# A change to a kernel

A Trainium2 kernel in raw Bass. Each change is traced through the code before it is run; then its result is given, and at the end why.

## The inputs

From the reference program:

~~~python
kernel_name = 'mk_flamingo_gated_d1_seqx_r2_4c112f'
~~~

The reference program's inputs, by name, type and shape:

~~~text
x: float32 [8, 224, 512]
ctx_1024: float32 [8, 750, 512]
g_xattn: float32 [1]
g_ffn: float32 [1]
L0_xattn_Wq: float32 [512, 512]
L0_xattn_Wk: float32 [512, 512]
L0_xattn_Wv: float32 [512, 512]
L0_xattn_Wo: float32 [512, 512]
L0_xattn_bo: float32 [512]
L0_ffn_gate_w: float32 [8, 512]
L0_ffn_gate_b: float32 [8]
L0_ffn_rms_w: float32 [8]
L0_ffn_w1: float32 [8, 512, 1024]
L0_ffn_b1: float32 [8, 1024]
L0_ffn_w2: float32 [8, 1024, 512]
L0_ffn_b2: float32 [8, 512]
~~~

## The kernel

This version passes the check below. Parts that the changes do not touch are left out, as marked.

~~~python
from contextlib import ExitStack
import concourse.bass as bass
from concourse import mybir
ALU = mybir.AluOpType
ACT = mybir.ActivationFunctionType
F32 = mybir.dt.float32
F32R = mybir.dt.float32r
AX = mybir.AxisListType
P = 128
B, NQ, D = 8, 224, 512
NK = 750
H, DH = 8, 64
G = 4
KC = D // P
QT = NQ // 2
KT = NK // 6
NKT = NK // KT
SK = NK // 3
HALVES = [(0, 376), (376, NK)]
N = B * NQ
NE, HID = 8, 1024
HT = HID // P
TT = N // P
CHUNKS = [(0, 4), (4, 4), (8, 3), (11, 3)]
LN_EPS = 1e-5
RMS_EPS = 1.1920928955078125e-07
TEMPERATURE = 0.5
NORM_EPS = 1e-6
def number(item, b):
    kind, db = item[0], item[1]
    n = b + db
    if kind == "C":
        return n * NKT + (item[2] + 1)
    if kind in ("X", "O", "Y"):
        return n * 2 + (item[2] + 1)
    if kind == "K":
        return n * 8 + (item[2] * 4 + item[3] * 2 + item[4] + 1)
    if kind == "Q":
        return n * 4 + (item[2] * 2 + item[3] + 1)
    if kind == "V":
        return n * 12 + (item[2] * 6 + item[3] + 1)
    if kind == "T":
        return n * 24 + (item[2] * 3 + item[3] + 1)
    if kind == "S" or kind == "R":
        return n * 16 + (item[2] * 2 + item[3] + 1)
    assert kind == "P"
    return n * 8 + (item[2] + 1)
def pair_number(b, pair):
    return b * 4 + (pair + 1)
BANKED = "CXKQVTOY"
FILL = [
    [[("K", 0, 1, 0, 0)], [("Q", 0, 1, 0)], [("K", 0, 1, 0, 1)], [("O", -1, 0)]],
    [[("O", -1, 1)], [("V", 0, 1, 0)], [("V", 0, 1, 1)], [("V", 0, 1, 2)]],
    [[("Y", -1, 0)], [("V", 0, 1, 3)], [("V", 0, 1, 4)], [("Y", -1, 1)]],
    [[("K", 0, 1, 1, 0)], [("Q", 0, 1, 1)], [("K", 0, 1, 1, 1)], [("V", 0, 1, 5)]],
    [[("C", 1, 0), ("C", 1, 1)], [("C", 1, 2)], [("C", 1, 3)], [("X", 1, 0)]],
    [[("K", 1, 0, 0, 0)], [("C", 1, 4)], [("X", 1, 1)], [("C", 1, 5), ("V", 1, 0, 0)]],
    [[("K", 1, 0, 0, 1)], [("Q", 1, 0, 0)], [("V", 1, 0, 1)], [("V", 1, 0, 2), ("V", 1, 0, 3)]],
    [[("K", 1, 0, 1, 0)], [("K", 1, 0, 1, 1)], [("Q", 1, 0, 1)], [("V", 1, 0, 4), ("V", 1, 0, 5)]],
]
def body_plan(first, last):
    plan = []
    for h in range(H):
        fill = [[i for i in f if not (first and i[1] < 0) and not (last and i[1] > 0)] for f in FILL[h]]
        nxt = (0, h + 1) if h < H - 1 else (1, 0)
        if not (last and nxt[0]):
            plan += [("S", *nxt, 0), ("S", *nxt, 1)]
        plan += fill[0]
        if not (last and nxt[0]):
            plan += [("R", *nxt, 0)]
        plan += [("T", 0, h, 0)] + fill[1]
        if not (last and nxt[0]):
            plan += [("R", *nxt, 1)]
        plan += [("T", 0, h, 1)] + fill[2] + [("T", 0, h, 2)] + fill[3] + [("P", 0, h)]
        plan += [("END", 0, h)]
    return plan
HEAD_PLAN = ([("C", 0, t) for t in range(3)] + [("X", 0, 0)] + [("C", 0, t) for t in range(3, 6)] + [("X", 0, 1)]
             + [("K", 0, 0, 0, 0), ("K", 0, 0, 0, 1), ("Q", 0, 0, 0), ("S", 0, 0, 0), ("S", 0, 0, 1),
                ("K", 0, 0, 1, 0), ("R", 0, 0, 0), ("K", 0, 0, 1, 1), ("R", 0, 0, 1), ("Q", 0, 0, 1)]
             + [("V", 0, 0, t) for t in range(6)])
TAIL_PLAN = [("O", 0, 0), ("O", 0, 1), ("Y", 0, 0), ("Y", 0, 1)]
def banks(plan, before):
    def in_turn(items):
        items = [i for i in items if i[0] in BANKED]
        return [((n - len(items)) % 3, i) for n, i in enumerate(items)]
    last = {bank: item for bank, item in in_turn(before)}
    out = {}
    for bank, item in in_turn(plan):
        out[item] = (bank, last.get(bank))
        last[bank] = item
    return out
def shifted(plan, d):
    return [(i[0], i[1] + d, *i[2:]) for i in plan]
def alone(eng, waits_passed):
    eng.sem_inc(waits_passed, 1)
def flamingo_kernel(nc, x, ctx, g_xattn, g_ffn, Wq, Wk, Wv, Wo, bo, gate_w, gate_b, rms_w, w1, b1, w2, b2, out,
                    x2_scratch, xt_scratch):
    FIRST, MIDDLE, LAST = body_plan(True, False), body_plan(False, False), body_plan(False, True)
    bank_of = {
        "head": banks(HEAD_PLAN, []),
        "first": banks(FIRST, HEAD_PLAN),
        "middle": banks(MIDDLE, shifted(MIDDLE, -1)),
        "last": banks(LAST, shifted(MIDDLE, -1)),
        "tail": banks(TAIL_PLAN, LAST),
# ... lines 105 to 107 left out
    with ExitStack() as st:
        def sem(name):
            return st.enter_context(nc.semaphore(name))
        def alloc(stack, name, shape, dt=F32):
            return stack.enter_context(nc.sbuf_tensor(name, shape, dt))
# ... lines 113 to 115 left out
        ps = [st.enter_context(nc.psum_tensor(f"bank{i}", [P, 512], F32)) for i in range(3)]
        ps_scores = [st.enter_context(nc.psum_tensor(f"scores{i}", [P, 4, 256], F32)) for i in range(2)]
        ps_pv = st.enter_context(nc.psum_tensor("pv_bank", [P, 512], F32))
        with ExitStack() as att:
            def a(name, shape, dt=F32):
                return alloc(att, name, shape, dt)
# ... lines 122 to 173 left out
        in_psum = {k: sem(f"{k}_in_psum") for k in "CXKQVTOYSP"}
        hi_out = {k: sem(f"{k}_hi_out") for k in "CXKQVTY"}
        lo_out = {k: sem(f"{k}_lo_out") for k in "CXKQVTOY"}
# ... lines 177 to 182 left out
        x_loaded = [sem(f"x_loaded{i}") for i in range(2)]
# ... lines 184 to 187 left out
        pv_swapped, pv_summed, att_hi, att_lo = sem("pv_swapped"), sem("pv_summed"), sem("att_hi"), sem("att_lo")
# ... lines 189 to 203 left out
        passed = {k: sem(f"{k}_waits_passed") for k in ("sp", "act", "dve", "pool")}
        block = st.enter_context(nc.Block())
        def batches(eng, run):
            run("first", FIRST, 0)
            with eng.Fori(1, B - 1) as b:
                run("middle", MIDDLE, b)
            run("last", LAST, B - 1)
        @block.sync
        def _(sp):
            def load_ctx(b, t):
                if isinstance(b, int) and b == 0:
                    if t >= 2:
                        sp.wait_ge(in_psum["C"], t - 1)
                else:
                    sp.wait_ge(in_psum["C"], b * NKT + (t - 1))
                    alone(sp, passed["sp"])
                sp.dma_start(ctx_raw[0:KT, t % 2, :], ctx[b, t * KT:(t + 1) * KT, :]).then_inc(ctx_loaded[t % 2], 16)
            def load_w(i, w):
                sp.dma_start(w_raw[:, i], w.rearrange("(c p) n -> p c n", p=P)).then_inc(w_loaded[i], 16)
            def load_x(b, qt):
                sp.dma_start(xa[0:QT, qt, :], x[b, qt * QT:(qt + 1) * QT, :]).then_inc(x_loaded[qt], 16)
            def load_xres(b, qt):
                sp.dma_start(xres[0:QT, qt, :], x[b, qt * QT:(qt + 1) * QT, :]).then_inc(xres_loaded[qt], 16)
            def store_x2(b, qt):
                sp.wait_ge(lo_out["O"], number(("O", 0, qt), b))
                alone(sp, passed["sp"])
                sp.dma_start(x2_scratch[b, qt * QT:(qt + 1) * QT, :], xres[0:QT, qt, :]).then_inc(x2_stored[qt], 16)
            def store_yT(b, qt):
                sp.wait_ge(lo_out["Y"], number(("Y", 0, qt), b))
                alone(sp, passed["sp"])
                for part in range(2):
                    sp.dma_start(xt_scratch[part, :, :, b, qt * QT:(qt + 1) * QT],
                                 yT[:, part].bitcast(F32)).then_inc(yT_stored, 16)
            def load_xres_next(b):
                for qt in range(2):
                    sp.wait_ge(x2_stored[qt], b * 16)
                    alone(sp, passed["sp"])
                    sp.wait_ge(ln_out, b * 4 + (qt + 1))
                    alone(sp, passed["sp"])
                    load_xres(b, qt)
# ... lines 244 to 248 left out
            for qt in range(2):
                load_x(0, qt)
            for t in range(2, NKT):
                load_ctx(0, t)
            load_w(1, Wq)
            load_w(2, Wv)
            load_w(3, Wo)
            sp.dma_start(bo_t[:, :], bo.partition_broadcast(P)).then_inc(bo_loaded, 16)
            def batch(name, plan, b):
                if name == "first":
                    sp.wait_ge(w_hi, 4)
                    sp.wait_ge(w_lo, 4)
                    for qt in range(2):
                        load_xres(b, qt)
                else:
                    store_x2(b - 1, 0)
                    store_x2(b - 1, 1)
                    load_xres_next(b)
                    store_yT(b - 1, 0)
                    store_yT(b - 1, 1)
                if name != "last":
                    for qt in range(2):
                        if name != "first":
                            sp.wait_ge(in_psum["Y"], number(("Y", -1, qt), b))
                            alone(sp, passed["sp"])
                        sp.wait_ge(in_psum["X"], number(("X", 0, qt), b))
                        alone(sp, passed["sp"])
                        load_x(b + 1, qt)
                    for t in range(NKT):
                        load_ctx(b + 1, t)
            batches(sp, batch)
            def load_piece(e, which, j, n):
                if not (isinstance(n, int) and n < 2):
                    sp.wait_ge(piece_split, n - 1)
                    alone(sp, passed["sp"])
                if which == 1:
                    src = w1[e, j * P:(j + 1) * P, :]
                    dst = w_stage[:, j % 2, :]
                else:
                    src = w2[e, 2 * j * P:(2 * j + 2) * P, :].rearrange("(c p) n -> p c n", p=P)
                    dst = w_stage[:, j % 2, :].rearrange("p (c n) -> p c n", c=2)
                sp.dma_start(dst, src).then_inc(stage_loaded[j % 2], 16)
            def load_xT(c):
                t0, nt = CHUNKS[c]
                tokens = slice(t0 * P, (t0 + nt) * P)
                for part in range(2):
                    sp.dma_start(xT[:, part, :, tokens].bitcast(F32),
                                 xt_scratch.rearrange("s p c b q -> s p c (b q)")[part, :, :, tokens]
                                 ).then_inc(xT_loaded[c], 16)
            sp.wait_ge(in_psum["V"], number(("V", 0, 1, 5), B - 1))
            sp.wait_ge(in_psum["Q"], number(("Q", 0, 1, 1), B - 1))
            sp.wait_ge(in_psum["P"], number(("P", 0, G - 1), B - 1))
            load_piece(0, 1, 0, 0)
            load_piece(0, 1, 1, 1)
# ... lines 303 to 305 left out
            load_piece(0, 1, 2, 2)
            load_piece(0, 1, 3, 3)
            for qt in range(2):
                store_x2(B - 1, qt)
            for qt in range(2):
                store_yT(B - 1, qt)
            sp.wait_ge(att_lo, pair_number(B - 1, 3))
            for qt in range(2):
                sp.wait_ge(x2_stored[qt], B * 16)
            sp.wait_ge(yT_stored, B * 64)
            sp.dma_start(b1_rows, b1.rearrange("e (t p) -> (e t) p", p=P)).then_inc(small_loaded, 16)
            sp.dma_start(gate_rows, gate_w).then_inc(small_loaded, 16)
            sp.dma_start(b2_rows, b2).then_inc(small_loaded, 16)
# ... lines 319 to 344 left out
        def _(pe):
            def three(bank, parts, first=True, last=True):
                n, total = 0, 3 * len(parts)
                for s, m in parts:
                    for i, j in ((0, 0), (0, 1), (1, 0)):
                        mm = pe.matmul(bank, s[i], m[j], start=first and n == 0, stop=last and n == total - 1)
                        n += 1
                return mm
            def transposes(bank, tile, rows, cols):
                for c in range(KC):
                    t = pe.transpose(bank[:, c * rows:(c + 1) * rows], tile[0:rows, c * cols:(c + 1) * cols],
                                     ident[0:rows, 0:rows])
                return t
            def make(item, b, bank_table):
                kind = item[0]
                n = number(item, b) if kind not in ("END",) else None
                if kind in BANKED:
                    i, before = bank_table[item]
                    bank = ps[i]
                    if before is not None:
                        pe.wait_ge(lo_out[before[0]], number(before, b))
                db = item[1]
                if kind == "C":
                    t = item[2]
                    pe.wait_ge(ctx_loaded[t % 2], (b + db) * 48 + 16 * (t // 2 + 1))
                    last = transposes(bank, ctx_raw[:, t % 2, :], KT, P)
                elif kind == "X":
                    pe.wait_ge(ln_out, n_ln(0, b + db, item[2]))
                    last = transposes(bank, xa[:, item[2], :], QT, P)
                elif kind == "Y":
                    pe.wait_ge(ln_out, n_ln(1, b + db, item[2]))
                    last = transposes(bank, xa[:, item[2], :], QT, P)
                elif kind == "K":
                    _, _, g, p, half = item
                    k0, k1 = HALVES[half]
                    pe.wait_ge(lo_out["C"], number(("C", db, (k1 - 1) // KT), b))
                    cols = slice((2 * g + p) * P, (2 * g + p + 1) * P)
                    keys = slice(k0, k1)
                    last = three(bank[:, 0:k1 - k0], [([wk[:, s, c, cols] for s in range(2)],
                                                    [ctxT[:, s, c, keys] for s in range(2)]) for c in range(KC)])
                elif kind == "Q":
                    _, _, g, p = item
                    pe.wait_ge(lo_out["X"], number(("X", db, 1), b))
                    cols = slice((2 * g + p) * P, (2 * g + p + 1) * P)
                    last = three(bank[:, 0:NQ], [([wq[:, s, c, cols] for s in range(2)],
                                                  [xnT[:, s, c, :] for s in range(2)]) for c in range(KC)])
                elif kind == "V":
                    _, _, g, t = item
                    pe.wait_ge(lo_out["C"], number(("C", db, t), b))
                    keys = slice(t * KT, (t + 1) * KT)
                    cols = slice(g * G * DH, (g + 1) * G * DH)
                    last = three(bank[0:KT, 0:G * DH], [([ctxT[:, s, c, keys] for s in range(2)],
                                                         [wv[:, s, c, cols] for s in range(2)]) for c in range(KC)])
                elif kind == "S":
                    _, _, h, qt = item
                    g, hh = h // G, h % G
                    pe.wait_ge(lo_out["K"], number(("K", db, g, hh // 2, 1), b))
                    pe.wait_ge(lo_out["Q"], number(("Q", db, g, hh // 2), b))
                    if not (isinstance(b, int) and n <= 2):
                        pe.wait_ge(exp_out, n - 2)
# ... lines 405 to 409 left out
                elif kind == "T":
                    _, _, h, k = item
                    pe.wait_ge(probs_scaled, number(("R", db, h, 1), b))
                    for kt in range(2 * k, 2 * k + 2):
                        for qt in range(2):
# ... lines 415 to 418 left out
                elif kind == "P":
                    h = item[2]
                    g, hh = h // G, h % G
                    odd = h % 2
                    pe.wait_ge(lo_out["V"], number(("V", db, g, NKT - 1), b))
                    if not (isinstance(b, int) and b == 0 and h < 2):
                        pe.wait_ge(pv_summed, b * 4 + h // 2)
                    for kt in range(NKT):
                        if kt % 2 == 0:
                            pe.wait_ge(lo_out["T"], number(("T", 0, h, kt // 2), b))
                        v = vst[g][0:KT, kt, hh // 2, 2 * odd:2 * odd + 2, :].rearrange("p s d -> p (s d)")
                        for s in range(2):
                            last = pe.matmul(ps_pv[:, odd * NQ:(odd + 1) * NQ], v,
                                             probsT[0:KT, s, kt // 2, (kt % 2) * NQ:(kt % 2 + 1) * NQ],
                                             start=kt == 0 and s == 0, stop=kt == NKT - 1 and s == 1)
                elif kind == "O":
                    qt = item[2]
                    pe.wait_ge(att_lo, pair_number(b + db, 3))
                    rows = slice(qt * QT, (qt + 1) * QT)
                    last = three(bank[0:QT, :], [([attT[:, s, c, rows] for s in range(2)],
                                                  [wo[:, s, c, :] for s in range(2)]) for c in range(KC)])
                else:
                    return
                last.then_inc(in_psum[kind], 1)
            pe.wait_ge(consts_set, 3)
            waited_w = set()
            for item in HEAD_PLAN:
                w = {"K": 0, "Q": 1, "V": 2}.get(item[0])
                if w is not None and w not in waited_w:
                    waited_w.add(w)
                    pe.wait_ge(w_lo, w + 1)
                make(item, 0, bank_of["head"])
            pe.wait_ge(w_lo, 4)
            def batch(name, plan, b):
                for item in plan:
                    if item[0] != "R":
                        make_or_skip(item, b, bank_of[name])
            def make_or_skip(item, b, table):
                if item[0] != "END":
                    make(item, b, table)
            batches(pe, batch)
            for item in TAIL_PLAN:
                make(item, B - 1, bank_of["tail"])
            pe.wait_ge(small_loaded, 48)
            pe.wait_ge(consts_set, 4)
            pe.wait_ge(lo_out["Y"], number(("Y", 0, 1), B - 1))
            pe.wait_ge(lo_out["O"], number(("O", 0, 1), B - 1))
            pe.transpose(ps[0][:, 0:NE * HT], b1_rows, ident[0:NE * HT, 0:NE * HT]).then_inc(small_psum, 1)
            for c in range(KC):
# ... lines 468 to 471 left out
            def ffn_in(e, c):
                t0, nt = CHUNKS[c]
                pe.wait_ge(piece_split, e * 8 + 4)
                for t in range(HT):
                    k = c * HT + t
                    if k >= 4:
                        pe.wait_ge(h_act, e * (4 * HT) + (k - 3))
                    three(hb[t % 4][:, 0:nt * P],
                          [([w1s[:, s, kc, t * P:(t + 1) * P] for s in range(2)],
                            [xT[:, s, kc, t0 * P:(t0 + nt) * P] for s in range(2)]) for kc in range(KC)]
                          ).then_inc(h_psum, 1)
            def ffn_out(e, c):
                t0, nt = CHUNKS[c]
                for t in range(nt):
# ... lines 486 to 496 left out
                    mm.then_inc(y_psum, 1)
            def expert(e, extra=None):
                for c in range(len(CHUNKS)):
                    ffn_in(e, c)
                    ffn_out(e, c)
# ... lines 502 to 524 left out
        def _(dve):
            def split_w(i, w):
                dve.wait_ge(w_hi, i + 1)
                dve.tensor_tensor(w[:, 1], w_raw[:, i], w[:, 0].bitcast(F32), ALU.subtract).then_inc(w_lo, 1)
            def lnorm_stats(which, b, src, slot):
                n = n_ln(which, b, slot % 2)
                dve.bn_stats(stats[0:QT, slot, :], src).then_inc(ln_step, 1)
                dve.wait_ge(ln_step, n * 2 - 1)
                alone(dve, passed["dve"])
                dve.bn_aggr(mean_var[0:QT, slot, :], stats[0:QT, slot, :]).then_inc(ln_step, 1)
                dve.wait_ge(ln_step, n * 2)
                dve.tensor_scalar(rstd[0:QT, slot:slot + 1], mean_var[0:QT, slot, 1:2], LN_EPS, None,
                                  ALU.add).then_inc(ln_var, 1)
            def lnorm_apply(which, b, src, dst, slot):
                dve.wait_ge(ln_rstd, n_ln(which, b, slot % 2))
                dve.tensor_scalar(dst, src, mean_var[0:QT, slot, 0:1], rstd[0:QT, slot:slot + 1],
                                  ALU.subtract, ALU.mult).then_inc(ln_out, 1)
            def load_norm_x(b, qt):
                dve.wait_ge(x_loaded[qt], b * 16 + 16)
                lnorm_stats(0, b, xa[0:QT, qt, :], qt)
                lnorm_apply(0, b, xa[0:QT, qt, :], xa[0:QT, qt, :], qt)
            def sub(out, a_, b_):
                return dve.tensor_tensor(out, a_, b_.bitcast(F32), ALU.subtract)
            def drain(item, b, bank_table):
                kind, db = item[0], item[1]
                if kind in ("R", "END", "P", "S", "O"):
                    return special(item, b, bank_table)
                bank = ps[bank_table[item][0]]
                n = number(item, b)
                dve.wait_ge(hi_out[kind], n)
                if kind == "C":
                    t = item[2]
                    cols = slice(t * KT, (t + 1) * KT)
                    last = sub(ctxT[:, 1, :, cols], bank[:, 0:KC * KT].rearrange("p (c k) -> p c k", c=KC),
                               ctxT[:, 0, :, cols])
                elif kind == "X":
                    cols = slice(item[2] * QT, (item[2] + 1) * QT)
                    last = sub(xnT[:, 1, :, cols], bank[:, 0:KC * QT].rearrange("p (c k) -> p c k", c=KC),
                               xnT[:, 0, :, cols])
                elif kind == "Y":
                    last = sub(yT[:, 1], bank[:, 0:KC * QT].rearrange("p (c k) -> p c k", c=KC), yT[:, 0])
                elif kind == "K":
                    _, _, g, p, half = item
                    keys = slice(*HALVES[half])
                    n = keys.stop - keys.start
                    sub(kst[g][64:128, 2 * p, keys], bank[0:64, 0:n], kst[g][0:64, 2 * p, keys])
                    last = sub(kst[g][0:64, 2 * p + 1, keys], bank[64:128, 0:n], kst[g][64:128, 2 * p + 1, keys])
                elif kind == "Q":
                    _, _, g, p = item
                    for odd in range(2):
                        src = slice(64 * odd, 64 * odd + 64)
                        for to in range(2):
                            last = dve.scalar_tensor_tensor(
                                qst[g][64 * to:64 * to + 64, 1, 2 * p + odd, :], bank[src, 0:NQ], DH ** -0.5,
                                qst[g][src, 0, 2 * p + odd, :].bitcast(F32), ALU.mult, ALU.subtract)
                elif kind == "V":
                    _, _, g, t = item
                    last = sub(vst[g][0:KT, t, :, 1:3, :],
                               bank[0:KT, 0:G * DH].rearrange("p (a s d) -> p a s d", a=2, s=2),
                               vst[g][0:KT, t, :, 0::3, :])
                elif kind == "T":
                    k = item[3]
                    last = sub(probsT[0:KT, 1, k, :], bank[0:KT, 0:2 * NQ], probsT[0:KT, 0, k, :])
                last.then_inc(lo_out[kind], 1)
            def special(item, b, bank_table):
                kind, db = item[0], item[1]
                if kind == "S":
                    _, _, h, qt = item
                    i = (h % 2) * 2 + qt
                    dve.wait_ge(in_psum["S"], number(item, b))
                    dve.tensor_reduce(neg_max[0:QT, i:i + 1], ps_scores[qt][0:QT, 0:3, 0:SK], AX.XY, ALU.max,
                                      negate=True).then_inc(max_out, 1)
                elif kind == "R":
                    _, _, h, qt = item
                    i = (h % 2) * 2 + qt
                    dve.wait_ge(exp_out, number(item, b))
                    dve.reciprocal(row_inv[0:QT, i:i + 1], row_sum[0:QT, i:i + 1]).then_inc(inv_out, 1)
                elif kind == "P" and item[2] % 2:
                    pair = pair_number(b, item[2] // 2)
                    dve.wait_ge(pv_swapped, pair)
                    if not (isinstance(b, int) and b == 0 and item[2] == 1):
                        dve.wait_ge(att_lo, pair - 1)
                    for odd in range(2):
                        rows = slice(64 * odd, 64 * odd + 64)
                        last = dve.tensor_tensor(att_sum[rows, :], ps_pv[rows, odd * NQ:(odd + 1) * NQ],
                                                 att_tmp[rows, :], ALU.add)
                    last.then_inc(pv_summed, 1)
                elif kind == "O":
                    qt = item[2]
                    n = number(item, b)
                    dve.wait_ge(in_psum["O"], n)
                    dve.wait_ge(xres_biased, n)
                    dve.scalar_tensor_tensor(xres[0:QT, qt, :], ps[bank_table[item][0]][0:QT, :], tanh_g[0:QT, 0:1],
                                             xres[0:QT, qt, :], ALU.mult, ALU.add).then_inc(lo_out["O"], 1)
                    dve.wait_ge(lo_out["O"], n)
                    lnorm_stats(1, b + db, xres[0:QT, qt, :], 2 + qt)
                    lnorm_apply(1, b + db, xres[0:QT, qt, :], xa[0:QT, qt, :], 2 + qt)
            dve.wait_ge(consts_set, 3)
            for qt in range(2):
                load_norm_x(0, qt)
            todo = [wk, wq, wv, wo]
            k = 0
            for item in HEAD_PLAN:
                if item in (("K", 0, 0, 0, 0), ("Q", 0, 0, 0), ("V", 0, 0, 0)):
                    pass
                if item in (("X", 0, 0), ("X", 0, 1), ("K", 0, 0, 0, 1), ("K", 0, 0, 1, 1)):
                    split_w(k, todo[k])
                    k += 1
                drain(item, 0, bank_of["head"])
            dve.wait_ge(bo_loaded, 16)
            dve.wait_ge(tanh_done, 1)
            dve.tensor_scalar(bo_t[:, :], bo_t[:, :], tanh_g[:, 0:1], None, ALU.mult).then_inc(bo_scaled, 1)
            def split_piece(e, which, j, n):
                dve.wait_ge(stage_loaded[j % 2], e * 64 + (16 * (j // 2 + 1) + 32 * (which - 1)))
                if which == 1:
                    dst = [w1s[:, s, j, :] for s in range(2)]
                else:
                    dst = [w2s[:, s, 2 * j:2 * j + 2, :].rearrange("p c n -> p (c n)") for s in range(2)]
                dve.tensor_copy(dst[0], w_stage[:, j % 2, :]).then_inc(piece_hi, 1)
                dve.wait_ge(piece_hi, n + 1)
                sub(dst[1], w_stage[:, j % 2, :], dst[0]).then_inc(piece_split, 1)
            def batch(name, plan, b):
                for item in plan:
                    drain(item, b, bank_of[name])
                    if item[0] == "END" and item[2] in (3, 4) and name != "last":
                        load_norm_x(b + 1, item[2] - 3)
                    if item[0] == "END" and item[2] >= 4 and name == "last":
                        split_piece(0, 1, item[2] - 4, item[2] - 4)
            batches(dve, batch)
            for item in TAIL_PLAN:
                drain(item, B - 1, bank_of["tail"])
            dve.memset(gate_st[:, :, :].bitcast(F32), 0.0).then_inc(small_out, 1)
            dve.wait_ge(small_psum, 1)
            dve.tensor_copy(b1T[:, :], ps[0][:, 0:NE * HT]).then_inc(small_out, 1)
# ... lines 659 to 665 left out
            def hidden(e, c, with_w2):
                t0, nt = CHUNKS[c]
                for t in range(HT):
                    k = c * HT + t
                    dve.wait_ge(h_act, e * (4 * HT) + (k + 1))
                    sub(hs[:, 1, t, 0:nt * P], h_full[:, t % 2, 0:nt * P], hs[:, 0, t, 0:nt * P]).then_inc(h_split, 1)
                    if with_w2 and t % 2 == 0:
                        split_piece(e, 2, t // 2, e * 8 + (4 + t // 2))
            def add_up(e, k):
                dve.wait_ge(y_psum, e * TT + (k + 1))
                dve.tensor_tensor(acc[:, k, :], ps[k % 2][:, :], acc[:, k, :], ALU.add).then_inc(y_added, 1)
# ... lines 677 to 691 left out
            def chain(ins):
                ins.then_inc(gate_step, 1)
                step[0] += 1
                dve.wait_ge(gate_step, step[0])
# ... lines 696 to 732 left out
        @block.scalar
        def _(act):
            def copy(dst, src, scale=1.0):
                return act.activation(dst, src, ACT.Copy, scale=scale)
            def hi(item, b, bank_table):
                kind, db = item[0], item[1]
                if kind in ("R", "END", "O"):
                    return
                n = number(item, b)
                if kind == "S":
                    _, _, h, qt = item
                    i = (h % 2) * 2 + qt
                    act.wait_ge(max_out, n)
                    if not (isinstance(b, int) and n <= 4):
                        act.wait_ge(in_psum["T"], number(("T", db, h, 2), b) - 6)
                        act.wait_ge(inv_out, n - 4)
                    act.activation(probs[0:QT, i, :].rearrange("p (a k) -> p a k", a=3),
                                   ps_scores[qt][0:QT, 0:3, 0:SK], ACT.Exp, bias=neg_max[0:QT, i:i + 1],
                                   accum_out=row_sum[0:QT, i:i + 1]).then_inc(exp_out, 1)
                    return
                if kind == "P":
                    if item[2] % 2:
                        pair = pair_number(b, item[2] // 2)
                        act.wait_ge(in_psum["P"], n)
                        if not (isinstance(b, int) and b == 0 and item[2] == 1):
                            act.wait_ge(pv_summed, pair - 1)
                        copy(att_tmp[0:64, :], ps_pv[64:128, 0:NQ])
                        copy(att_tmp[64:128, :], ps_pv[0:64, NQ:2 * NQ]).then_inc(pv_swapped, 1)
                    return
                bank = ps[bank_table[item][0]]
                act.wait_ge(in_psum[kind], n)
                if kind == "C":
                    t = item[2]
                    if db:
                        act.wait_ge(in_psum["K"], number(("K", 0, 1, 1, 1), b))
                        act.wait_ge(in_psum["V"], number(("V", 0, 1, 5), b))
                    last = copy(ctxT[:, 0, :, t * KT:(t + 1) * KT],
                                bank[:, 0:KC * KT].rearrange("p (c k) -> p c k", c=KC))
                elif kind == "X":
                    if db:
                        act.wait_ge(in_psum["Q"], number(("Q", 0, 1, 1), b))
                    cols = slice(item[2] * QT, (item[2] + 1) * QT)
                    last = copy(xnT[:, 0, :, cols], bank[:, 0:KC * QT].rearrange("p (c k) -> p c k", c=KC))
                elif kind == "Y":
                    if item[2] == 1:
                        act.wait_ge(yT_stored, (b + db) * 64 + 32)
                    elif not (isinstance(b, int) and b + db == 0):
                        act.wait_ge(yT_stored, (b + db) * 64)
                    last = copy(yT[:, 0], bank[:, 0:KC * QT].rearrange("p (c k) -> p c k", c=KC))
                elif kind == "K":
# ... lines 783 to 818 left out
            def gelu(e, c):
                t0, nt = CHUNKS[c]
                for t in range(HT):
                    k = c * HT + t
                    act.wait_ge(h_psum, e * (4 * HT) + (k + 1))
                    if k >= 2:
                        act.wait_ge(h_split, e * (4 * HT) + (k - 1))
                    alone(act, passed["act"])
                    bias = b1T[:, bass.ds(e * HT + t, 1)]
                    act.activation(h_full[:, t % 2, 0:nt * P], hb[t % 4][:, 0:nt * P], ACT.Gelu, bias=bias)
                    act.activation(hs[:, 0, t, 0:nt * P], hb[t % 4][:, 0:nt * P], ACT.Gelu,
                                   bias=bias).then_inc(h_act, 1)
# ... lines 831 to 847 left out
        def _(pool):
# ... lines 849 to 853 left out
            pool.wait_ge(consts_set, 3)
            def inv_sqrt(which, b, slot):
                pool.wait_ge(ln_var, n_ln(which, b, slot % 2))
                pool.tensor_tensor(rstd[0:QT, slot:slot + 1], rstd[0:QT, slot:slot + 1], minus_half[0:QT, 0:1],
                                   ALU.pow).then_inc(ln_rstd, 1)
            def handle(item, b):
                kind, db = item[0], item[1]
                if kind == "R":
                    _, _, h, qt = item
                    i = (h % 2) * 2 + qt
                    pool.wait_ge(inv_out, number(item, b))
                    alone(pool, passed["pool"])
                    pool.tensor_scalar(probs[0:QT, i, :], probs[0:QT, i, :], row_inv[0:QT, i:i + 1], None,
                                       ALU.mult).then_inc(probs_scaled, 1)
                elif kind == "P" and item[2] % 2:
                    pair = item[2] // 2
                    n = pair_number(b, pair)
                    pool.wait_ge(pv_summed, n)
                    if pair == 0 and not (isinstance(b, int) and b == 0):
                        pool.wait_ge(in_psum["O"], b * 2)
                    alone(pool, passed["pool"])
                    pool.tensor_copy(attT[:, 0, pair, :], att_sum[:, :]).then_inc(att_hi, 1)
                    pool.wait_ge(att_hi, n)
                    pool.tensor_tensor(attT[:, 1, pair, :], att_sum[:, :], attT[:, 0, pair, :].bitcast(F32),
                                       ALU.subtract).then_inc(att_lo, 1)
                elif kind == "O":
                    inv_sqrt(1, b + db, 2 + item[2])
            def bias_x(b):
                pool.wait_ge(bo_scaled, 1)
                for qt in range(2):
                    pool.wait_ge(xres_loaded[qt], b * 16 + 16)
                    pool.tensor_tensor(xres[0:QT, qt, :], xres[0:QT, qt, :], bo_t[0:QT, :],
                                       ALU.add).then_inc(xres_biased, 1)
            for qt in range(2):
                inv_sqrt(0, 0, qt)
            for item in HEAD_PLAN:
                handle(item, 0)
            def batch(name, plan, b):
                for item in plan:
                    handle(item, b)
                    if item[0] == "END" and item[2] in (3, 4) and name != "last":
                        inv_sqrt(0, b + 1, item[2] - 3)
                    if item[0] == "END" and item[2] == 2:
                        bias_x(b)
            batches(pool, batch)
            for item in TAIL_PLAN:
                handle(item, B - 1)
            pool.wait_ge(small_loaded, 48)
            pool.memset(ones8, 1.0).then_inc(consts_set, 1)
            pool.wait_ge(gate_step, 7)
            pool.tensor_tensor(gate_small[:, 2, :], gate_small[:, 1, :], minus_half[:, 0:TT],
                               ALU.pow).then_inc(gate_pow, 1)
def n_ln(which, b, qt):
    if which == 0:
        if isinstance(b, int) and b == 0:
            return qt + 1
        return b * 4 + (qt - 1)
    if isinstance(b, int) and b == B - 1:
        return 4 * B - 2 + qt + 1
    return b * 4 + (qt + 5)
_INS = ['x', 'ctx_1024', 'g_xattn', 'g_ffn', 'L0_xattn_Wq', 'L0_xattn_Wk', 'L0_xattn_Wv', 'L0_xattn_Wo',
        'L0_xattn_bo', 'L0_ffn_gate_w', 'L0_ffn_gate_b', 'L0_ffn_rms_w', 'L0_ffn_w1', 'L0_ffn_b1', 'L0_ffn_w2',
        'L0_ffn_b2']
def kernel(**inputs):
# ... lines 918 to 923 left out
    for name in _INS:
        a = _np.ascontiguousarray(inputs[name])
        arrays[f"in_{name}"] = a
        args.append(nc.dram_tensor(f"in_{name}", a.shape, _mybir.dt.from_np(a.dtype), kind="ExternalInput").ap())
    args.append(nc.dram_tensor("out_0", (B, NQ, D), F32, kind="ExternalOutput").ap())
    args.append(nc.dram_tensor("x2_scratch", (B, NQ, D), F32, kind="Internal").ap())
    args.append(nc.dram_tensor("xt_scratch", (2, P, KC, B, NQ), F32, kind="Internal").ap())
# ... lines 931 to 934 left out
~~~

## The check

Each version is built for the chip and then run in the instruction-level simulator with its race detector on. The run must end, and the outputs must be finite and agree with the reference within bounds. A version can fail by a data race, a semaphore race, a deadlock, NaN or inf, wrong values, a read of memory that it has not written, or a refusal by the build. The simulator fills memory that was never written with NaN and refuses most reads of bytes that still belong to an earlier tile.

## Change 1, to the kernel above

~~~diff
--- before.py
+++ after.py
@@ -43,42 +43,50 @@
         return n * 24 + (item[2] * 3 + item[3] + 1)
     if kind == "S" or kind == "R":
         return n * 16 + (item[2] * 2 + item[3] + 1)
+    if kind == "D":
+        return n * 4 + (item[2] + 1)
     assert kind == "P"
     return n * 8 + (item[2] + 1)
-def pair_number(b, pair):
-    return b * 4 + (pair + 1)
 BANKED = "CXKQVTOY"
 FILL = [
     [[("K", 0, 1, 0, 0)], [("Q", 0, 1, 0)], [("K", 0, 1, 0, 1)], [("O", -1, 0)]],
-    [[("O", -1, 1)], [("V", 0, 1, 0)], [("V", 0, 1, 1)], [("V", 0, 1, 2)]],
-    [[("Y", -1, 0)], [("V", 0, 1, 3)], [("V", 0, 1, 4)], [("Y", -1, 1)]],
-    [[("K", 0, 1, 1, 0)], [("Q", 0, 1, 1)], [("K", 0, 1, 1, 1)], [("V", 0, 1, 5)]],
-    [[("C", 1, 0), ("C", 1, 1)], [("C", 1, 2)], [("C", 1, 3)], [("X", 1, 0)]],
-    [[("K", 1, 0, 0, 0)], [("C", 1, 4)], [("X", 1, 1)], [("C", 1, 5), ("V", 1, 0, 0)]],
-    [[("K", 1, 0, 0, 1)], [("Q", 1, 0, 0)], [("V", 1, 0, 1)], [("V", 1, 0, 2), ("V", 1, 0, 3)]],
-    [[("K", 1, 0, 1, 0)], [("K", 1, 0, 1, 1)], [("Q", 1, 0, 1)], [("V", 1, 0, 4), ("V", 1, 0, 5)]],
+    [[("O", -1, 1)], [("K", 0, 1, 1, 0)], [("V", 0, 1, 0)], []],
+    [[("V", 0, 1, 1)], [("K", 0, 1, 1, 1)], [("Y", -1, 0), ("V", 0, 1, 2)], [("V", 0, 1, 3)]],
+    [[("V", 0, 1, 4)], [("Y", -1, 1), ("C", 1, 0)], [("Q", 0, 1, 1)], [("C", 1, 1), ("V", 0, 1, 5)]],
+    [[("C", 1, 2), ("C", 1, 3)], [("V", 1, 0, 0)], [("K", 1, 0, 0, 0)], [("C", 1, 4), ("X", 1, 0)]],
+    [[("V", 1, 0, 1)], [("C", 1, 5), ("X", 1, 1)], [("V", 1, 0, 2)], [("K", 1, 0, 0, 1)]],
+    [[("Q", 1, 0, 0)], [("K", 1, 0, 1, 0)], [], [("V", 1, 0, 3)]],
+    [[("K", 1, 0, 1, 1)], [("Q", 1, 0, 1)], [("V", 1, 0, 4)], [("V", 1, 0, 5)]],
 ]
+NORMS = {
+    ("O", -1, 0): [("L", -1, 1, 0)], ("T", 0, 1, 0): [("A", -1, 1, 0)],
+    ("O", -1, 1): [("L", -1, 1, 1)], ("T", 0, 1, 1): [("A", -1, 1, 1)],
+    ("T", 0, 3, 2): [("L", 1, 0, 0)], ("P", 0, 3): [("L", 1, 0, 1)],
+    ("T", 0, 4, 0): [("A", 1, 0, 0)], ("T", 0, 4, 1): [("A", 1, 0, 1)],
+}
 def body_plan(first, last):
     plan = []
     for h in range(H):
-        fill = [[i for i in f if not (first and i[1] < 0) and not (last and i[1] > 0)] for f in FILL[h]]
+        fill = FILL[h]
         nxt = (0, h + 1) if h < H - 1 else (1, 0)
-        if not (last and nxt[0]):
-            plan += [("S", *nxt, 0), ("S", *nxt, 1)]
-        plan += fill[0]
-        if not (last and nxt[0]):
-            plan += [("R", *nxt, 0)]
-        plan += [("T", 0, h, 0)] + fill[1]
-        if not (last and nxt[0]):
-            plan += [("R", *nxt, 1)]
-        plan += [("T", 0, h, 1)] + fill[2] + [("T", 0, h, 2)] + fill[3] + [("P", 0, h)]
-        plan += [("END", 0, h)]
-    return plan
-HEAD_PLAN = ([("C", 0, t) for t in range(3)] + [("X", 0, 0)] + [("C", 0, t) for t in range(3, 6)] + [("X", 0, 1)]
+        items = [("S", *nxt, 0), ("S", *nxt, 1)]
+        if h % 2 == 0:
+            items.append(("D", 0, h // 2 - 1) if h else ("D", -1, 3))
+        items += [("R", *nxt, 0), ("R", *nxt, 1)] + fill[0]
+        items += [("T", 0, h, 0)] + fill[1] + [("T", 0, h, 1)] + fill[2] + [("T", 0, h, 2)] + fill[3]
+        items += [("P", 0, h)]
+        for item in items:
+            plan += [item] + NORMS.get(item, [])
+        if last and h >= G:
+            plan.append(("W", 0, h - G))
+    return [i for i in plan if not (first and i[1] < 0) and not (last and i[1] > 0)]
+HEAD_PLAN = ([("L", 0, 0, 0), ("L", 0, 0, 1), ("A", 0, 0, 0), ("A", 0, 0, 1)]
+             + [("C", 0, t) for t in range(3)] + [("X", 0, 0)] + [("C", 0, t) for t in range(3, 6)] + [("X", 0, 1)]
              + [("K", 0, 0, 0, 0), ("K", 0, 0, 0, 1), ("Q", 0, 0, 0), ("S", 0, 0, 0), ("S", 0, 0, 1),
-                ("K", 0, 0, 1, 0), ("R", 0, 0, 0), ("K", 0, 0, 1, 1), ("R", 0, 0, 1), ("Q", 0, 0, 1)]
+                ("R", 0, 0, 0), ("R", 0, 0, 1), ("K", 0, 0, 1, 0), ("K", 0, 0, 1, 1), ("Q", 0, 0, 1)]
              + [("V", 0, 0, t) for t in range(6)])
-TAIL_PLAN = [("O", 0, 0), ("O", 0, 1), ("Y", 0, 0), ("Y", 0, 1)]
+TAIL_PLAN = [("D", 0, 3), ("O", 0, 0), ("L", 0, 1, 0), ("A", 0, 1, 0), ("O", 0, 1), ("L", 0, 1, 1), ("A", 0, 1, 1),
+             ("Y", 0, 0), ("Y", 0, 1)]
 def banks(plan, before):
     def in_turn(items):
         items = [i for i in items if i[0] in BANKED]
@@ -255,6 +263,9 @@
             load_w(3, Wo)
             sp.dma_start(bo_t[:, :], bo.partition_broadcast(P)).then_inc(bo_loaded, 16)
             def batch(name, plan, b):
+                if name != "last":
+                    load_ctx(b + 1, 0)
+                    load_ctx(b + 1, 1)
                 if name == "first":
                     sp.wait_ge(w_hi, 4)
                     sp.wait_ge(w_lo, 4)
@@ -264,18 +275,20 @@
                     store_x2(b - 1, 0)
                     store_x2(b - 1, 1)
                     load_xres_next(b)
-                    store_yT(b - 1, 0)
-                    store_yT(b - 1, 1)
-                if name != "last":
-                    for qt in range(2):
+                for qt in range(2):
+                    if name != "first":
+                        store_yT(b - 1, qt)
+                    if name != "last":
                         if name != "first":
                             sp.wait_ge(in_psum["Y"], number(("Y", -1, qt), b))
                             alone(sp, passed["sp"])
                         sp.wait_ge(in_psum["X"], number(("X", 0, qt), b))
                         alone(sp, passed["sp"])
                         load_x(b + 1, qt)
-                    for t in range(NKT):
-                        load_ctx(b + 1, t)
+                        load_ctx(b + 1, 2 + qt)
+                if name != "last":
+                    load_ctx(b + 1, 4)
+                    load_ctx(b + 1, 5)
             batches(sp, batch)
             def load_piece(e, which, j, n):
                 if not (isinstance(n, int) and n < 2):
@@ -309,7 +322,7 @@
                 store_x2(B - 1, qt)
             for qt in range(2):
                 store_yT(B - 1, qt)
-            sp.wait_ge(att_lo, pair_number(B - 1, 3))
+            sp.wait_ge(att_lo, number(("D", 0, 3), B - 1))
             for qt in range(2):
                 sp.wait_ge(x2_stored[qt], B * 16)
             sp.wait_ge(yT_stored, B * 64)
@@ -357,7 +370,9 @@
                 return t
             def make(item, b, bank_table):
                 kind = item[0]
-                n = number(item, b) if kind not in ("END",) else None
+                if kind in "RDLAW":
+                    return
+                n = number(item, b)
                 if kind in BANKED:
                     i, before = bank_table[item]
                     bank = ps[i]
@@ -433,7 +448,7 @@
                                              start=kt == 0 and s == 0, stop=kt == NKT - 1 and s == 1)
                 elif kind == "O":
                     qt = item[2]
-                    pe.wait_ge(att_lo, pair_number(b + db, 3))
+                    pe.wait_ge(att_lo, number(("D", db, 3), b))
                     rows = slice(qt * QT, (qt + 1) * QT)
                     last = three(bank[0:QT, :], [([attT[:, s, c, rows] for s in range(2)],
                                                   [wo[:, s, c, :] for s in range(2)]) for c in range(KC)])
@@ -451,11 +466,7 @@
             pe.wait_ge(w_lo, 4)
             def batch(name, plan, b):
                 for item in plan:
-                    if item[0] != "R":
-                        make_or_skip(item, b, bank_of[name])
-            def make_or_skip(item, b, table):
-                if item[0] != "END":
-                    make(item, b, table)
+                    make(item, b, bank_of[name])
             batches(pe, batch)
             for item in TAIL_PLAN:
                 make(item, B - 1, bank_of["tail"])
@@ -539,16 +550,25 @@
                 dve.wait_ge(ln_rstd, n_ln(which, b, slot % 2))
                 dve.tensor_scalar(dst, src, mean_var[0:QT, slot, 0:1], rstd[0:QT, slot:slot + 1],
                                   ALU.subtract, ALU.mult).then_inc(ln_out, 1)
-            def load_norm_x(b, qt):
-                dve.wait_ge(x_loaded[qt], b * 16 + 16)
-                lnorm_stats(0, b, xa[0:QT, qt, :], qt)
-                lnorm_apply(0, b, xa[0:QT, qt, :], xa[0:QT, qt, :], qt)
             def sub(out, a_, b_):
                 return dve.tensor_tensor(out, a_, b_.bitcast(F32), ALU.subtract)
             def drain(item, b, bank_table):
                 kind, db = item[0], item[1]
-                if kind in ("R", "END", "P", "S", "O"):
+                if kind in "RDPSO":
                     return special(item, b, bank_table)
+                if kind == "L":
+                    which, qt = item[2:]
+                    if which == 0:
+                        dve.wait_ge(x_loaded[qt], (b + db) * 16 + 16)
+                        return lnorm_stats(0, b + db, xa[0:QT, qt, :], qt)
+                    dve.wait_ge(lo_out["O"], number(("O", db, qt), b))
+                    return lnorm_stats(1, b + db, xres[0:QT, qt, :], 2 + qt)
+                if kind == "A":
+                    which, qt = item[2:]
+                    src = xres if which else xa
+                    return lnorm_apply(which, b + db, src[0:QT, qt, :], xa[0:QT, qt, :], 2 * which + qt)
+                if kind == "W":
+                    return split_piece(0, 1, item[2], item[2])
                 bank = ps[bank_table[item][0]]
                 n = number(item, b)
                 dve.wait_ge(hi_out[kind], n)
@@ -599,11 +619,11 @@
                     i = (h % 2) * 2 + qt
                     dve.wait_ge(exp_out, number(item, b))
                     dve.reciprocal(row_inv[0:QT, i:i + 1], row_sum[0:QT, i:i + 1]).then_inc(inv_out, 1)
-                elif kind == "P" and item[2] % 2:
-                    pair = pair_number(b, item[2] // 2)
-                    dve.wait_ge(pv_swapped, pair)
-                    if not (isinstance(b, int) and b == 0 and item[2] == 1):
-                        dve.wait_ge(att_lo, pair - 1)
+                elif kind == "D":
+                    n = number(item, b)
+                    dve.wait_ge(pv_swapped, n)
+                    if not (isinstance(b, int) and n == 1):
+                        dve.wait_ge(att_lo, n - 1)
                     for odd in range(2):
                         rows = slice(64 * odd, 64 * odd + 64)
                         last = dve.tensor_tensor(att_sum[rows, :], ps_pv[rows, odd * NQ:(odd + 1) * NQ],
@@ -616,17 +636,10 @@
                     dve.wait_ge(xres_biased, n)
                     dve.scalar_tensor_tensor(xres[0:QT, qt, :], ps[bank_table[item][0]][0:QT, :], tanh_g[0:QT, 0:1],
                                              xres[0:QT, qt, :], ALU.mult, ALU.add).then_inc(lo_out["O"], 1)
-                    dve.wait_ge(lo_out["O"], n)
-                    lnorm_stats(1, b + db, xres[0:QT, qt, :], 2 + qt)
-                    lnorm_apply(1, b + db, xres[0:QT, qt, :], xa[0:QT, qt, :], 2 + qt)
             dve.wait_ge(consts_set, 3)
-            for qt in range(2):
-                load_norm_x(0, qt)
             todo = [wk, wq, wv, wo]
             k = 0
             for item in HEAD_PLAN:
-                if item in (("K", 0, 0, 0, 0), ("Q", 0, 0, 0), ("V", 0, 0, 0)):
-                    pass
                 if item in (("X", 0, 0), ("X", 0, 1), ("K", 0, 0, 0, 1), ("K", 0, 0, 1, 1)):
                     split_w(k, todo[k])
                     k += 1
@@ -646,10 +659,6 @@
             def batch(name, plan, b):
                 for item in plan:
                     drain(item, b, bank_of[name])
-                    if item[0] == "END" and item[2] in (3, 4) and name != "last":
-                        load_norm_x(b + 1, item[2] - 3)
-                    if item[0] == "END" and item[2] >= 4 and name == "last":
-                        split_piece(0, 1, item[2] - 4, item[2] - 4)
             batches(dve, batch)
             for item in TAIL_PLAN:
                 drain(item, B - 1, bank_of["tail"])
@@ -736,7 +745,7 @@
                 return act.activation(dst, src, ACT.Copy, scale=scale)
             def hi(item, b, bank_table):
                 kind, db = item[0], item[1]
-                if kind in ("R", "END", "O"):
+                if kind in "RDLAWO":
                     return
                 n = number(item, b)
                 if kind == "S":
@@ -752,9 +761,9 @@
                     return
                 if kind == "P":
                     if item[2] % 2:
-                        pair = pair_number(b, item[2] // 2)
+                        pair = number(("D", 0, item[2] // 2), b)
                         act.wait_ge(in_psum["P"], n)
-                        if not (isinstance(b, int) and b == 0 and item[2] == 1):
+                        if not (isinstance(b, int) and pair == 1):
                             act.wait_ge(pv_summed, pair - 1)
                         copy(att_tmp[0:64, :], ps_pv[64:128, 0:NQ])
                         copy(att_tmp[64:128, :], ps_pv[0:64, NQ:2 * NQ]).then_inc(pv_swapped, 1)
@@ -765,7 +774,7 @@
                     t = item[2]
                     if db:
                         act.wait_ge(in_psum["K"], number(("K", 0, 1, 1, 1), b))
-                        act.wait_ge(in_psum["V"], number(("V", 0, 1, 5), b))
+                        act.wait_ge(in_psum["V"], number(("V", 0, 1, t), b))
                     last = copy(ctxT[:, 0, :, t * KT:(t + 1) * KT],
                                 bank[:, 0:KC * KT].rearrange("p (c k) -> p c k", c=KC))
                 elif kind == "X":
@@ -865,9 +874,9 @@
                     alone(pool, passed["pool"])
                     pool.tensor_scalar(probs[0:QT, i, :], probs[0:QT, i, :], row_inv[0:QT, i:i + 1], None,
                                        ALU.mult).then_inc(probs_scaled, 1)
-                elif kind == "P" and item[2] % 2:
-                    pair = item[2] // 2
-                    n = pair_number(b, pair)
+                elif kind == "D":
+                    pair = item[2]
+                    n = number(item, b)
                     pool.wait_ge(pv_summed, n)
                     if pair == 0 and not (isinstance(b, int) and b == 0):
                         pool.wait_ge(in_psum["O"], b * 2)
@@ -876,25 +885,22 @@
                     pool.wait_ge(att_hi, n)
                     pool.tensor_tensor(attT[:, 1, pair, :], att_sum[:, :], attT[:, 0, pair, :].bitcast(F32),
                                        ALU.subtract).then_inc(att_lo, 1)
-                elif kind == "O":
-                    inv_sqrt(1, b + db, 2 + item[2])
+                    if pair == 1:
+                        bias_x(b)
+                elif kind == "L":
+                    which, qt = item[2:]
+                    inv_sqrt(which, b + db, 2 * which + qt)
             def bias_x(b):
                 pool.wait_ge(bo_scaled, 1)
                 for qt in range(2):
                     pool.wait_ge(xres_loaded[qt], b * 16 + 16)
                     pool.tensor_tensor(xres[0:QT, qt, :], xres[0:QT, qt, :], bo_t[0:QT, :],
                                        ALU.add).then_inc(xres_biased, 1)
-            for qt in range(2):
-                inv_sqrt(0, 0, qt)
             for item in HEAD_PLAN:
                 handle(item, 0)
             def batch(name, plan, b):
                 for item in plan:
                     handle(item, b)
-                    if item[0] == "END" and item[2] in (3, 4) and name != "last":
-                        inv_sqrt(0, b + 1, item[2] - 3)
-                    if item[0] == "END" and item[2] == 2:
-                        bias_x(b)
             batches(pool, batch)
             for item in TAIL_PLAN:
                 handle(item, B - 1)
~~~

### Trace

1. Hunks in order.
 - `number` gains "D" (4 per batch); `pair_number` goes.
 - `FILL` is reordered; `NORMS` hangs "L" (stats) and "A" (apply) on plan items.
 - `body_plan`: D(h//2-1) comes at even h, both R before fill 0, "W" replaces END, one filter at the end. HEAD and TAIL gain L, A, D.
 - SP: ctx 0 and 1 load at the top of a batch; yT stores, x loads and ctx 2..5 interleave.
 - PE, DVE, ACT and Pool dispatch on the new kinds. ACT's C waits on V(0,1,t) instead of V(0,1,5). `bias_x` moves from END 2 to D(0,1), at h=4.
 - No buffer, bank count or shape changes.

2. Numbering. The old pair value is `b * 4 + (pair + 1)`; D gives `n * 4 + (item[2] + 1)`. D(-1,3) at b gives 4b; D(0,0) at b=0 gives 1, matching the `n == 1` exemption. The tail gives 7*4+4=32, as SP's `att_lo` wait asks. Every printed `pair_number` use is replaced. `kind in "RDLAW"` returns on PE before `number`, and ACT's "RDLAWO" does too, so L, A and W never reach the assert.

3. Do the counters still rise in plan order? K: h0 (1,0,0),(1,0,1); h1 (1,1,0); h2 (1,1,1); then next batch's (0,0,0) h4, (0,0,1) h5, (0,1,0) h6, (0,1,1) h7. V(0,1,0..5): h1, h2 three, h3 two; V(1,0,0..5): h4, h5 two, h6, h7 two. Q: h0, h3, h6, h7. C(1,0..5): h3 two, h4 three, h5 one. O, Y and X stay in order. All match `number`.

4. Are producers ahead of readers? S(4) at h3 needs K(1,0,1) and Q(1,0), both h0. S(6) at h5 needs Q(1,1), h3. P(4) needs V(1,5), h3. K(1,0,0,0) needs C index 375//125=3, at h4 fill 0, ahead of fill 2. K(1,0,0,1) needs C(1,5), h5 fill 1, ahead of fill 3. Next S(0) at h7 needs K from h5 and Q from h6. X(1,0) at h4 fill 3 follows A(1,0,0) after T(4,0); X(1,1) at h5 follows A(1,0,1). Q(1,0,0) follows X(1,1).

5. Does C(1,0) overwrite ctxT too early, since V(0,1,4) and V(0,1,5) come around it? C(1,t) writes columns 125t..125t+124. V(0,1,t) reads exactly those, and ACT waits `in_psum["V"]` for that t. K reads wider spans, but `number(("K", 0, 1, 1, 1), b)` is the batch's last K. V(0,1,5), after C(1,1), reads columns 625..749; C(1,5) waits for it. DVE's low part follows `hi_out`. The narrower wait is exact.

6. kst, vst and qst overwrites. The ACT lines for K, Q, V and T are partly left out. From printed waits: at h4 ACT has passed `max_out` for S(5), so S(3) is done before K(1,0,0,0) replaces kst[0]. It has passed `in_psum["P"]` for P(3) before V(1,0,0) replaces vst[0], and P(7) before V(0,1,0) at h1 replaces vst[1]. Both high and low writes follow.

7. ps_pv with D moved into the next head. ACT swaps at odd P; D sums during the next even h. P(2) waits `pv_summed` at 4b+1, which is D(0,0) at h2, earlier in the plan. P(0) waits 4b, which is D(-1,3) at h0. P(1) and P(3) ask the same values. PE cannot write while DVE reads. att_tmp's rewrite waits pair-1, and att_sum's rewrite waits `att_lo` n-1. Pool's D(0,0) waits O at 2b, both O being earlier. O(-1,0) waits `att_lo` 4b from D at h0, before fill 3. No cycle.

8. R moved up. DVE runs S0, S1, D, R0, R1. R needs ACT's two Exp, which need T(h-1,2) and `inv_out` n-4, both from earlier iterations. PE's S waits `exp_out` n-2. row_inv is safe: exp n follows T(h-1,2), which follows `probs_scaled` of R(h-1,1). HEAD has the same order; `split_w` keys X0, X1, K(0,0,0,1) and K(0,0,1,1) remain before what needs them.

9. Layer norms. Counter n: head 1,2; batch 0's L(1,0) 3,4; batch 1's L(-1,1) 5,6, then 7,8; last 29,30; tail 31,32. L order equals A order, so `ln_step`, `ln_var`, `ln_rstd` and `ln_out` stay sequential. L0, L1, A0, A1 use separate slots of stats, mean_var and rstd. The Trainium skill warns that a same-engine read after write on VectorE is unsafe without a semaphore: bn_aggr and the variance op wait `ln_step`, apply waits `ln_rstd`, and L after O waits `lo_out["O"]`. Each closes its own pair.

10. xa and xres. A(-1,1,qt) writes xa after DVE passed X(b)'s `hi_out`, hence PE's read. `load_x(b + 1, qt)` waits Y(-1,qt) and X(0,qt). xres is reloaded after `x2_stored` 16b and `ln_out` 4b+qt+1, which is exactly A(-1,1,qt). `bias_x` at D(0,1) waits the load; O of the next batch waits `xres_biased`. Order closed.

11. SP deadlock, middle b. Top: ctx 0 waits C 6(b+1)-1=C(b,4), ctx 1 waits C(b,5), both past. store_x2 and load_xres need O and A from h0 and h1. Then store_yT 0 (Y0, h2), load_x 0, ctx 2 waiting C(1,0); store_yT 1 (Y1, before C(1,0) on PE), load_x 1, ctx 3 waiting C(1,1). L(1,0,0) after T(3,2) needs only load_x 0; L(1,0,1) after P(3) needs C(1,0) from fill 1. ACT's Y1 waits store 0, already issued. ctx 4 and 5 wait C(1,2) and C(1,3) at h4 fill 0; C(1,4) and C(1,5) follow. The first batch skips Y; the last skips loads. Each wait points backwards in the plan.

12. ctx loads sharing `ctx_loaded`: each new load waits for the C that read the slot, which already waited the former load's full count. So a partial 16 cannot satisfy a wait.

13. Banks. `banks` counts from the plan's end, so the last three banked items hold banks 0,1,2 in FIRST and MIDDLE alike (both end V(1,0,4), T(0,7,2), V(1,0,5)). PE waits `lo_out` of the former holder, drained earlier on DVE.

14. W in the last batch. SP loads pieces after V(0,1,5), Q(0,1,1) and P(3); all K precede V5, and Y1 at h3 fill 1 precedes it too. Which buffers the stage and w1s overlay is left out; a moved bo_t read at h4 would matter only if bo_t were overlaid. No printed line shows that.

15. No fault was found. The riskiest new access is C(1,0) into ctxT during pending V reads, closed by `number(("V", 0, 1, t), b)`. The residue is the unseen aliasing and ACT lines. The forecast is a pass.

Verdict before the run: it passes the check (chance of passing: 83 in 100).

### Result

The version passed the check.

## Why change 1 passed

A near version deadlocked:

~~~text
DeadlockException: Deadlock detected!
simulate(): machine quiescent with 26 timeline(s) still parked — deadlock:
  core 0 I-118: parked on SemWait { wait: SyncWait { sync_type: semaphore, id: 100, ant_name: Some("C_in_psum"), wait_mode: sem_ge_reg, wait_value: None, wait_reg: Some("SP_tmp_106") }, receive_overhead_ns: 0 }
  core 0 I-1243: parked on SemWait { wait: SyncWait { sync_type: semaphore, id: 150, ant_name: Some("probs_scaled"), wait_mode: sem_ge_imm, wait_value: Some(12), wait_reg: None }, receive_overhead_ns: 29 }
[cut]
~~~

From that version to this one:

~~~diff
--- before.py
+++ after.py
@@ -886,9 +886,9 @@
                     pool.tensor_tensor(attT[:, 1, pair, :], att_sum[:, :], attT[:, 0, pair, :].bitcast(F32),
                                        ALU.subtract).then_inc(att_lo, 1)
+                    if pair == 1:
+                        bias_x(b)
                 elif kind == "L":
                     which, qt = item[2:]
                     inv_sqrt(which, b + db, 2 * which + qt)
-                    if which == 0 and qt == 1:
-                        bias_x(b + db)
             def bias_x(b):
                 pool.wait_ge(bo_scaled, 1)
~~~

Progress is the easiest thing to break here. Pool runs its plan in order, so `bias_x` must not wait for a load that needs later Pool work. In the passing version it runs after D(0,1), at h=4 of batch b, and waits `xres_loaded[qt]` at 16b+16. For b above 0, SP issues that load once O(-1,qt) is stored and A(-1,1,qt) is done, all at h0 and h1 of the same batch. The line that keeps this right is `if pair == 1:` with `bias_x(b)`.

The near version called `bias_x(b + db)` after L with which 0 and qt 1. In the first batch that is L(1,0,1), after P(0,3), so Pool waits for `xres_loaded[0]` at 32. That load needs O of batch 0, which PE issues only in batch 1. Pool has scaled R through R(0,4,1), number 10. T(0,5,0) needs R(0,5,1), number 12: the message's `probs_scaled` wait of 12. PE stops before C(1,5), number 12. SP, in the loop at b=1, is likely parked on that value in `load_ctx(2, 1)`, ahead of `load_xres_next`. The Pool wait itself lies in the cut part, so its place is likely. The rule, a cycle of in-order streams, comes from the code and the message.

The trace in hindsight. The forecast was right. Step 11 decided progress: it traced SP's loads and found `store_x2` and `load_xres` fed by h0 and h1. Step 10 tied `bias_x` to its load and to O, but never asked whether Pool's wait at h4 could block later R items; that had to be read from step 11. Step 11 is false in "the last skips loads": the last batch skips ctx and x loads, but `load_xres_next(b)` still runs there. Steps 6 and 14 rested partly on left-out lines. The pass settles for the simulator step 6's unseen ACT waits and step 14's doubt about bo_t; it shows nothing about the chip.

To carry over. When work with a wait moves to another plan item on an in-order engine, name the batch whose load it awaits and check that this load needs no item which the same engine must serve later.
